# Retuned the build-time planner: a shared DMA bandwidth model, a readiness rule for choosing tensor work, and finer waits in the feed-forward second matmul

A Trainium2 kernel in Tile, reviewed for correctness before it was run.

## The reference

~~~python
import numpy as np
import jax
import jax.numpy as jnp
def _softmax(x, axis=-1):
    return jax.nn.softmax(x, axis=axis)
def _gelu(x):
    return jax.nn.gelu(x, approximate=True)
def _silu(x):
    return jax.nn.silu(x)
def _sigmoid(x):
    return jax.nn.sigmoid(x)
def _layernorm(x, axis=-1, eps=1e-5):
    m = jnp.mean(x, axis=axis, keepdims=True)
    v = jnp.var(x, axis=axis, keepdims=True)
    return (x - m) / jnp.sqrt(v + eps)
def _scatter_add(tgt, idx, src, axis=0):
    return tgt.at[idx].add(src)
def _segment_sum(src, seg, n):
    return jax.ops.segment_sum(src, seg, n)
kernel_name = 'mk_adj_seq_d2_adj_256_eec3ce'
def setup_inputs(seed: int = 0):
    np.random.seed(seed)
    _w = jnp.asarray
    def _rec_inputs():
        import jax
        import jax.numpy as jnp
        _gk = jax.random.key(seed)
        x = -0.0005207 + 1.001 * jax.random.normal(jax.random.fold_in(_gk, 1), (64, 256, 256), jnp.float32)
        _w = (1.0 + jnp.arange(256, dtype=jnp.float32)) ** -0.5
        _w = _w / _w.mean()
        _pij = jnp.clip(0.03125 * _w[:, None] * _w[None, :], 0.0, 1.0)
        _a = jax.random.uniform(jax.random.fold_in(_gk, 2), (64, 256, 256)) < _pij
        adj = _a.astype(jnp.int32)
        return x, adj
    x, adj = _rec_inputs()
    def _L0_gnn_setup():
        import jax, jax.numpy as jnp
        import numpy as np
        ALPHA = 0.2
        NEG = -9000000000000000.0
        EPS = 1e-05
        def _gat(h, adj, W, a, out_features):
            Wh = jnp.matmul(h, W)
            Wh1 = jnp.matmul(Wh, a[:out_features])
            Wh2 = jnp.matmul(Wh, a[out_features:])
            e = Wh1 + jnp.swapaxes(Wh2, 1, 2)
            e = jax.nn.leaky_relu(e, negative_slope=ALPHA)
            scores = jnp.where(adj > 0, e, NEG)
            att = jax.nn.softmax(scores, axis=1)
            return jnp.matmul(att, Wh)
        def _layernorm(x, g, b):
            mu = jnp.mean(x, axis=-1, keepdims=True)
            var = jnp.var(x, axis=-1, keepdims=True)
            return (x - mu) * jax.lax.rsqrt(var + EPS) * g + b
        key = jax.random.key(seed)
        ks = jax.random.split(key, 8)
        B, N, F, H = (2, 4096, 256, 1024)
        x = jax.random.normal(ks[0], (B, N, F), dtype=jnp.float32)
        adj = jax.random.randint(ks[1], (B, N, N), 0, 2, dtype=jnp.int32)
        def xavier(k, shape):
            fan_in, fan_out = (shape[0], shape[1])
            lim = np.sqrt(6.0 / (fan_in + fan_out))
            return jax.random.uniform(k, shape, jnp.float32, -lim, lim)
        return {'x': x, 'adj': adj, 'W1': xavier(ks[2], (F, F)), 'a1': xavier(ks[3], (2 * F, 1)), 'W2': xavier(ks[4], (F, F)), 'a2': xavier(ks[5], (2 * F, 1)), 'w_ff1': xavier(ks[6], (F, H)), 'b_ff1': jnp.zeros((H,), jnp.float32), 'w_ff2': xavier(ks[7], (H, F)), 'b_ff2': jnp.zeros((F,), jnp.float32), 'g_ln1': jnp.ones((F,), jnp.float32), 'b_ln1': jnp.zeros((F,), jnp.float32), 'g_ln2': jnp.ones((F,), jnp.float32), 'b_ln2': jnp.zeros((F,), jnp.float32)}
    _L0_gnn_all = _L0_gnn_setup()
    _L0_gnn_in = {k: v for k, v in _L0_gnn_all.items() if k in ('W1', 'a1', 'W2', 'a2', 'w_ff1', 'b_ff1', 'w_ff2', 'b_ff2', 'g_ln1', 'b_ln1', 'g_ln2', 'b_ln2', )}
    del _L0_gnn_all
    def _L1_gnn_setup():
        import jax, jax.numpy as jnp
        import numpy as np
        B, N, D = (8, 1024, 256)
        H = 8
        DH = D // H
        R = 4
        FF = 1024
        EPS = 1e-05
        def _lin(k, fan_in, shape):
            return jax.random.normal(k, shape, jnp.float32) * (1.0 / np.sqrt(fan_in))
        def _ln(x, g, b):
            m = x.mean(-1, keepdims=True)
            v = ((x - m) ** 2).mean(-1, keepdims=True)
            return (x - m) * jax.lax.rsqrt(v + EPS) * g + b
        key = jax.random.key(seed)
        ks = jax.random.split(key, 16)
        src = jax.random.normal(ks[0], (B, N, D), jnp.float32)
        adj_matrix = jax.random.randint(ks[1], (B, N, N), 0, 5, dtype=jnp.int32)
        Wq = _lin(ks[2], D, (D, D))
        bq = jnp.zeros((D,), jnp.float32)
        Wk = _lin(ks[3], D, (D, D))
        bk = jnp.zeros((D,), jnp.float32)
        Wv = _lin(ks[4], D, (R, D, D))
        bv = jnp.zeros((R, D), jnp.float32)
        Wo = _lin(ks[5], D, (D, D))
        bo = jnp.zeros((D,), jnp.float32)
        W1 = _lin(ks[6], D, (D, FF))
        b1 = jnp.zeros((FF,), jnp.float32)
        W2 = _lin(ks[7], FF, (FF, D))
        b2 = jnp.zeros((D,), jnp.float32)
        g1 = jnp.ones((D,), jnp.float32)
        beta1 = jnp.zeros((D,), jnp.float32)
        g2 = jnp.ones((D,), jnp.float32)
        beta2 = jnp.zeros((D,), jnp.float32)
        return dict(src=src, adj_matrix=adj_matrix, Wq=Wq, bq=bq, Wk=Wk, bk=bk, Wv=Wv, bv=bv, Wo=Wo, bo=bo, W1=W1, b1=b1, W2=W2, b2=b2, g1=g1, beta1=beta1, g2=g2, beta2=beta2)
    _L1_gnn_all = _L1_gnn_setup()
    _L1_gnn_in = {k: v for k, v in _L1_gnn_all.items() if k in ('Wq', 'bq', 'Wk', 'bk', 'Wv', 'bv', 'Wo', 'bo', 'W1', 'b1', 'W2', 'b2', 'g1', 'beta1', 'g2', 'beta2', )}
    del _L1_gnn_all
    return {
        "x": x,
        "adj": adj,
        "L0_gnn_W1": _L0_gnn_in["W1"],
        "L0_gnn_a1": _L0_gnn_in["a1"],
        "L0_gnn_W2": _L0_gnn_in["W2"],
        "L0_gnn_a2": _L0_gnn_in["a2"],
        "L0_gnn_w_ff1": _L0_gnn_in["w_ff1"],
        "L0_gnn_b_ff1": _L0_gnn_in["b_ff1"],
        "L0_gnn_w_ff2": _L0_gnn_in["w_ff2"],
        "L0_gnn_b_ff2": _L0_gnn_in["b_ff2"],
        "L0_gnn_g_ln1": _L0_gnn_in["g_ln1"],
        "L0_gnn_b_ln1": _L0_gnn_in["b_ln1"],
        "L0_gnn_g_ln2": _L0_gnn_in["g_ln2"],
        "L0_gnn_b_ln2": _L0_gnn_in["b_ln2"],
        "L1_gnn_Wq": _L1_gnn_in["Wq"],
        "L1_gnn_bq": _L1_gnn_in["bq"],
        "L1_gnn_Wk": _L1_gnn_in["Wk"],
        "L1_gnn_bk": _L1_gnn_in["bk"],
        "L1_gnn_Wv": _L1_gnn_in["Wv"],
        "L1_gnn_bv": _L1_gnn_in["bv"],
        "L1_gnn_Wo": _L1_gnn_in["Wo"],
        "L1_gnn_bo": _L1_gnn_in["bo"],
        "L1_gnn_W1": _L1_gnn_in["W1"],
        "L1_gnn_b1": _L1_gnn_in["b1"],
        "L1_gnn_W2": _L1_gnn_in["W2"],
        "L1_gnn_b2": _L1_gnn_in["b2"],
        "L1_gnn_g1": _L1_gnn_in["g1"],
        "L1_gnn_beta1": _L1_gnn_in["beta1"],
        "L1_gnn_g2": _L1_gnn_in["g2"],
        "L1_gnn_beta2": _L1_gnn_in["beta2"],
    }
def reference(x, adj, L0_gnn_W1, L0_gnn_a1, L0_gnn_W2, L0_gnn_a2, L0_gnn_w_ff1, L0_gnn_b_ff1, L0_gnn_w_ff2, L0_gnn_b_ff2, L0_gnn_g_ln1, L0_gnn_b_ln1, L0_gnn_g_ln2, L0_gnn_b_ln2, L1_gnn_Wq, L1_gnn_bq, L1_gnn_Wk, L1_gnn_bk, L1_gnn_Wv, L1_gnn_bv, L1_gnn_Wo, L1_gnn_bo, L1_gnn_W1, L1_gnn_b1, L1_gnn_W2, L1_gnn_b2, L1_gnn_g1, L1_gnn_beta1, L1_gnn_g2, L1_gnn_beta2):
    import jax
    import jax.numpy as jnp
    def _L0_gnn_ref(x, adj, W1, a1, W2, a2, w_ff1, b_ff1, w_ff2, b_ff2, g_ln1, b_ln1, g_ln2, b_ln2):
        import jax, jax.numpy as jnp
        import numpy as np
        ALPHA = 0.2
        NEG = -9000000000000000.0
        EPS = 1e-05
        def _gat(h, adj, W, a, out_features):
            Wh = jnp.matmul(h, W)
            Wh1 = jnp.matmul(Wh, a[:out_features])
            Wh2 = jnp.matmul(Wh, a[out_features:])
            e = Wh1 + jnp.swapaxes(Wh2, 1, 2)
            e = jax.nn.leaky_relu(e, negative_slope=ALPHA)
            scores = jnp.where(adj > 0, e, NEG)
            att = jax.nn.softmax(scores, axis=1)
            return jnp.matmul(att, Wh)
        def _layernorm(x, g, b):
            mu = jnp.mean(x, axis=-1, keepdims=True)
            var = jnp.var(x, axis=-1, keepdims=True)
            return (x - mu) * jax.lax.rsqrt(var + EPS) * g + b
        Fout = W1.shape[1]
        residual = x
        h = _gat(x, adj, W1, a1, Fout)
        h = _gat(h, adj, W2, a2, W2.shape[1])
        h = _layernorm(residual + h, g_ln1, b_ln1)
        residual2 = h
        ff = jnp.matmul(jax.nn.relu(jnp.matmul(h, w_ff1) + b_ff1), w_ff2) + b_ff2
        return _layernorm(residual2 + ff, g_ln2, b_ln2)
    def _L1_gnn_ref(src, adj_matrix, Wq, bq, Wk, bk, Wv, bv, Wo, bo, W1, b1, W2, b2, g1, beta1, g2, beta2):
        import jax, jax.numpy as jnp
        import numpy as np
        B, N, D = (8, 1024, 256)
        H = 8
        DH = D // H
        R = 4
        FF = 1024
        EPS = 1e-05
        def _lin(k, fan_in, shape):
            return jax.random.normal(k, shape, jnp.float32) * (1.0 / np.sqrt(fan_in))
        def _ln(x, g, b):
            m = x.mean(-1, keepdims=True)
            v = ((x - m) ** 2).mean(-1, keepdims=True)
            return (x - m) * jax.lax.rsqrt(v + EPS) * g + b
        Bb, Nn, Dm = src.shape
        h, dh = (H, Dm // H)
        q = (src @ Wq + bq).reshape(Bb, Nn, h, dh).transpose(0, 2, 1, 3)
        k = (src @ Wk + bk).reshape(Bb, Nn, h, dh).transpose(0, 2, 1, 3)
        scores = jnp.einsum('bhid,bhjd->bhij', q, k) / np.sqrt(dh)
        attn = jax.nn.softmax(scores, axis=-1)
        out = jnp.zeros_like(q)
        for r in range(Wv.shape[0]):
            v_r = (src @ Wv[r] + bv[r]).reshape(Bb, Nn, h, dh).transpose(0, 2, 1, 3)
            mask = (adj_matrix == r)[:, None]
            out = out + jnp.einsum('bhij,bhjd->bhid', attn * mask, v_r)
        attn_out = out.transpose(0, 2, 1, 3).reshape(Bb, Nn, Dm) @ Wo + bo
        x = _ln(src + attn_out, g1, beta1)
        ff = jax.nn.gelu(x @ W1 + b1, approximate=False) @ W2 + b2
        return _ln(x + ff, g2, beta2)
    x = _L0_gnn_ref(x, adj, L0_gnn_W1, L0_gnn_a1, L0_gnn_W2, L0_gnn_a2, L0_gnn_w_ff1, L0_gnn_b_ff1, L0_gnn_w_ff2, L0_gnn_b_ff2, L0_gnn_g_ln1, L0_gnn_b_ln1, L0_gnn_g_ln2, L0_gnn_b_ln2)
    x = _L1_gnn_ref(x, adj, L1_gnn_Wq, L1_gnn_bq, L1_gnn_Wk, L1_gnn_bk, L1_gnn_Wv, L1_gnn_bv, L1_gnn_Wo, L1_gnn_bo, L1_gnn_W1, L1_gnn_b1, L1_gnn_W2, L1_gnn_b2, L1_gnn_g1, L1_gnn_beta1, L1_gnn_g2, L1_gnn_beta2)
    return x
~~~

## The kernel before

This version passed the check below.

Parts that the change does not touch are left out, as marked.

~~~python
import math
from contextlib import ExitStack
from itertools import chain
import concourse.bass as bass
import concourse.tile as tile
from concourse import mybir
from concourse.masks import make_identity
from concourse._compat import with_exitstack
F32 = mybir.dt.float32
I32 = mybir.dt.int32
U8 = mybir.dt.uint8
U32 = mybir.dt.uint32
AF = mybir.ActivationFunctionType
ALU = mybir.AluOpType
AX = mybir.AxisListType
P = 128
NEG = -9000000000000000.0
ALPHA = 0.2
EPS = 1e-5
SAFE = 1e25
STEEP = 30.0
SHIFT = 40.0
EVEN = 1e-37
HURRIED = 2
START = {"tensor": 12.0, "vector": 11.0, "scalar": 12.0, "gpsimd": 0.0, "sync": 40.0}
@with_exitstack
def two_layers(ctx: ExitStack, tc: tile.TileContext, t: dict, out: bass.AP, flag: bass.AP):
    nc = tc.nc
    B, N, D = out.shape
    NPAIR = B // 2
    KC = D // P
    FF = t["L0_gnn_w_ff1"].shape[1]
    NF = FF // P
    R = t["L1_gnn_Wv"].shape[0]
    H = 8
    DH = D // H
    HQ = P // DH
    SCALE = 1.0 / math.sqrt(DH)
    assert N == 256 and D == 256 and R == 4
    const = ctx.enter_context(tc.tile_pool(name="const", bufs=1))
    io = ctx.enter_context(tc.tile_pool(name="io", bufs=1))
    ident = const.tile([P, P], F32, name="ident")
    make_identity(nc, ident)
    shift = const.tile([P, 1], F32, name="shift")
    nc.vector.memset(shift, -SHIFT)
    mhalf = const.tile([P, 4], F32, name="mhalf")
    nc.vector.memset(mhalf, -0.5)
    ones = const.tile([P, DH], F32, name="ones")
    nc.vector.memset(ones, 1.0)
    reach = const.tile([P, NPAIR, 2 * KC], F32, name="reach")
    most = const.tile([P, NPAIR, 4], F32, name="most")
    steep = const.tile([P, NPAIR, 2], F32, name="steep")
    rises = [const.tile([P, 2, 32], F32, name=f"rise{n}") for n in range(2)]
    for rise in rises:
        nc.vector.memset(rise, 0.0)
    def weights(name, pool=const):
        w = t[name]
        kc, m = w.shape[0] // P, w.shape[1]
        s = pool.tile([P, kc, m], F32, name="w_" + name)
        nc.sync.dma_start(s, w.rearrange("(c p) m -> p c m", p=P))
        return s
    def on_all(name, n, pool=const):
        v = t[name]
        s = pool.tile([P, n], F32, name="b_" + name)
        nc.sync.dma_start(s, bass.AP(tensor=v.tensor, offset=v.offset, ap=[[0, P], [1, n]]))
        return s
    def column(name):
        s = const.tile([P, t[name].shape[1]], F32, name="c_" + name)
        nc.sync.dma_start(s, t[name])
        return s
    w12 = const.tile([P, KC, D + 4], F32, name="w12")
    with tc.tile_pool(name="setup", bufs=1) as setup, \
            tc.tile_pool(name="psetup", bufs=2, space=bass.MemoryType.PSUM) as psetup:
        w1T, a2 = weights("L0_gnn_W1T", setup), on_all("L0_gnn_a2", 2 * D, setup)
        right = setup.tile([P, KC, D + 4], F32, name="right")
        nc.sync.dma_start(right[:, :, :D], t["L0_gnn_W2"].rearrange("(c p) m -> p c m", p=P))
        nc.sync.dma_start(right[:, :, D + 2:], t["L0_gnn_a1c"])
        junk = setup.tile([P, D], F32, name="junk")
        for s in range(2):
# ... lines 80 to 83 left out
        for m in range(KC):
            pw = psetup.tile([P, 512], F32, name="pw")
# ... lines 86 to 89 left out
    work = ctx.enter_context(tc.tile_pool(name="work", bufs=1))
    small = ctx.enter_context(tc.tile_pool(name="small", bufs=4))
    scratch = ctx.enter_context(tc.tile_pool(name="scratch", bufs=4, space=bass.MemoryType.DRAM))
    psum = ctx.enter_context(tc.tile_pool(name="psum", bufs=8, space=bass.MemoryType.PSUM))
    def bank():
        return psum.tile([P, 512], F32, name="ps")
    engines = {"tensor": mybir.EngineType.PE, "vector": mybir.EngineType.DVE, "scalar": mybir.EngineType.Activation,
               "gpsimd": mybir.EngineType.Pool, "sync": mybir.EngineType.SP}
    clock = dict(START)
    waiting = {engine: [] for engine in engines if engine != "tensor"}
    alone = {}
    free = {name: [0.0] * n for name, n in (("bank", 8), ("a", 2 * HQ), ("m", 2 * HQ), ("h", 2 * HQ), ("yb", 2), ("yT", 3), ("yTa", 1),
                                             ("xT", 1), ("rows", 1), ("e", 2), ("adjT", 3), ("x", 4))}
    table = [None]
    class Event:
        def __init__(self):
            self.time, self.then = None, []
    def happens(event, time):
        event.time = time
        for piece in event.then:
            piece["missing"] -= 1
            piece["ready"] = max(piece["ready"], time)
            if not piece["missing"]:
                waiting[piece["engine"]].append(piece)
    def put(engine, us, emit, *events, rank=1, lag=0.15, function=None, needs=None, frees=(), event=None):
        piece = {"engine": engine, "us": us, "emit": emit, "rank": rank, "lag": lag, "function": function,
                 "needs": needs, "frees": frees, "event": event or Event(), "ready": 0.0, "missing": 0}
        for e in events:
            if e.time is None:
                piece["missing"] += 1
                e.then.append(piece)
            else:
                piece["ready"] = max(piece["ready"], e.time)
        if not piece["missing"]:
            waiting[engine].append(piece)
        return piece["event"]
    def frees_at(time, names):
        for name in names:
            free[name].append(time)
    def begins(engine, ready, needs, count=1):
        if needs:
            if len(free[needs]) < count:
                return None
            ready = max(ready, sorted(free[needs])[count - 1])
        return max(ready, clock[engine])
    def takes(needs, count=1):
        for _ in range(count if needs else 0):
            free[needs].remove(min(free[needs]))
    def at_time(us):
        event = Event()
        event.time = us
        return event
    def took(us):
        clock["tensor"] += us
        return at_time(clock["tensor"] + 0.15)
    last, seen = {}, [0]
    def keep_order():
        traced = nc.cur_bb.bb.instructions
        for ins in traced[seen[0]:]:
            if ins.engine in engines.values():
                if ins.engine in last:
                    tc.add_manual_dep(ins, last[ins.engine].name, mybir.DependencyInfo(
                        mybir.DependencyClass.NoSync, mybir.DependencyReason.DATA), reason="plan")
                last[ins.engine] = ins
        seen[0] = len(traced)
    def run(besides, ways, together):
        going, ways = [[besides, *next(besides)]], iter(ways)
        together += 1
        while True:
            while len(going) < together and (way := next(ways, None)) is not None:
                going.append([way, *next(way)])
            first = []
            for engine, pieces in waiting.items():
                times = [(at, n) for n, p in enumerate(pieces) if (at := begins(engine, p["ready"], p["needs"])) is not None]
                if times:
                    first.append((min(times)[0], engine, times))
            times = []
            for n, (way, events, name, banks, *more) in enumerate(going):
                if alone.get(name) in (None, way) and all(e.time is not None for e in events):
                    at = begins("tensor", max([e.time for e in events], default=0.0), "bank" if banks else None, banks)
                    for needs in more:
                        at = None if at is None else begins("tensor", at, needs)
                    if at is not None:
                        times.append((at, n))
            if times:
                first.append((min(times)[0], "tensor", times))
            if not first:
                assert not going
                return
            now, engine, times = min(first)
            able = [n for at, n in times if at <= now]
            clock[engine] = now
            if engine == "tensor":
                g = going[min(able, key=lambda n: (going[n][2] == "ff" or alone.get("ff") is going[n][0], n))]
                if g[2]:
                    alone[g[2]] = g[0]
                takes("bank", g[3])
                for needs in g[4:]:
                    takes(needs)
                step = next(g[0], None)
                if step is None:
                    together -= g[0] is besides
                    going.remove(g)
                else:
                    g[1:] = step
            else:
                piece = waiting[engine].pop(min(able, key=lambda n: (waiting[engine][n]["rank"], waiting[engine][n]["ready"])))
                takes(piece["needs"])
                if piece["function"] and piece["function"] != table[0]:
                    table[0] = piece["function"]
                    clock[engine] += 1.3
                piece["emit"]()
                clock[engine] += piece["us"]
                end = clock[engine] + piece["lag"]
                frees_at(end, piece["frees"])
                happens(piece["event"], end)
            keep_order()
    def done_with(name):
        del alone[name]
    def of_graph(b):
        return slice(2 * b, 2 * b + 2)
    def load(pair, at=None):
        to, rows = {}, slice(2 * pair, 2 * pair + 2)
        def xT():
            to["xT"] = io.tile([P, KC, 512], F32, name="xT")
            nc.sync.dma_start(to["xT"], t["xT"][pair].rearrange("(c p) b n -> p c (b n)", p=P))
        def adjT():
            to["adjT"] = io.tile([P, 4, N], I32, name="adjT", bufs=3)
            nc.sync.dma_start(to["adjT"], t["adjT"][rows].rearrange("b (c p) n -> p (b c) n", p=P))
        def x():
            to["x"] = io.tile([P, 4, D], F32, name="x", bufs=4)
            nc.sync.dma_start(to["x"], t["x"][rows].rearrange("b (c p) d -> p (b c) d", p=P))
        if at is None:
            return to, [put("sync", 0.5, emit, rank=3, lag=4.0, needs=emit.__name__) for emit in (xT, adjT, x)]
        for emit in (xT, adjT, x):
            takes(emit.__name__, free[emit.__name__] != [])
            emit()
        return to, [at_time(at)] * 3
    def addends(y, there, at, layer, pair):
        rise = rises[layer]
        ratio, at_home = small.tile([P, 4], F32, name="ratio"), {}
        of_kind = rise.rearrange("p j (n s) -> p n j s", n=4)[:, :, :, 0]
        def largest():
            nc.vector.tensor_reduce(steep[:, pair, layer:layer + 1], y[:, :, at:at + 2], axis=AX.XY, op=ALU.max,
                                    apply_absolute_value=True)
        def exps():
            e1 = y[:, :, at].rearrange("p (b j) -> p b j", b=2)
            nc.scalar.activation(of_kind[:, 0::2], e1, AF.Exp, bias=shift[:, 0:1])
            nc.scalar.activation(of_kind[:, 1::2], e1, AF.Exp, bias=shift[:, 0:1], scale=ALPHA)
            nc.scalar.activation(ratio, y[:, :, at + 1], AF.Exp, scale=ALPHA - 1.0)
        put("vector", 0.15, largest, *there, rank=3)
        there = put("scalar", 0.6, exps, *there, rank=0, function="exp")
        if pair < HURRIED:
            yield [there], None, 4, "rows"
            at_home["rows"] = rows = work.tile([P, 8, 4, 32], F32, name="rows")
            copied = []
            for n in range(4):
# ... lines 247 to 249 left out
                def copy(n=n, p=p):
                    nc.scalar.activation(rows[:, :, n], p[:, :N].rearrange("p (q c) -> p q c", q=8), AF.Copy)
                copied.append(put("scalar", 0.33, copy, took(0.3), rank=0, frees=["bank"]))
            return at_home, ratio, copied
        def turn():
            at_home["blocks"] = small.tile([P, 2, 32], F32, name="blocks", bufs=2)
            nc.vector.transpose(at_home["blocks"].rearrange("p j c -> p (j c)"), rise.rearrange("p j c -> p (j c)"))
        def store():
            at_home["row"] = scratch.tile([2, 16, 32], F32, name="row")
            nc.sync.dma_start(at_home["row"].rearrange("j q c -> q j c"), at_home["blocks"][0:P:8])
        def spread():
            at_home["rows"] = rows = work.tile([P, 8, 4, 32], F32, name="rows")
            nc.sync.dma_start(rows.rearrange("p q n c -> p (q n c)"),
                              at_home["row"].rearrange("j q c -> (j q c)").partition_broadcast(P))
        there = put("vector", 0.2, turn, there, rank=0)
        there = put("sync", 0.4, store, there, rank=0, lag=1.9)
        return at_home, ratio, [put("sync", 0.4, spread, there, rank=0, lag=3.8, needs="rows")]
    def gat_weights(y, at, at_home, ratio, there, to, empty, b):
        of = {}
        def weigh(j):
            k = 2 * b + j
            if j == 0:
                of["e"] = work.tile([P, 2, N], F32, name="e", bufs=2)
                of["sums"], of["rs"] = small.tile([P, 2], F32, name="sums"), small.tile([P, 2], F32, name="rs")
            e, sums, rs, rows = of["e"], of["sums"], of["rs"], at_home["rows"]
            nc.vector.scalar_tensor_tensor(e[:, j].rearrange("p (q c) -> p q c", q=8), rows[:, :, 2 * b + 1],
                                           ratio[:, k:k + 1], rows[:, :, 2 * b], op0=ALU.mult, op1=ALU.max)
            nc.vector.scalar_tensor_tensor(e[:, j], to["adjT"][:, k], empty[:, k:k + 1], e[:, j],
                                           op0=ALU.max, op1=ALU.min, accum_out=sums[:, j:j + 1])
            if j == 1:
                nc.vector.reciprocal(rs, sums)
        def scale():
            for j in range(2):
                k = 2 * b + j
                nc.scalar.activation(y[:, k, :at], y[:, k, :at], AF.Copy, scale=of["rs"][:, j:j + 1])
        there = put("vector", 0.9, lambda: weigh(0), *there, rank=0, needs="e")
        there = put("vector", 1.0, lambda: weigh(1), there, rank=0, frees=["rows"] * b)
        return of, put("scalar", 0.85, scale, there, rank=0)
    def gat_layers(pair, to, loads):
        yield loads[:1], "gat", 2
        empty = small.tile([P, 4], F32, name="empty")
        y = work.tile([P, 4, D + 4], F32, name="xw", bufs=2)
        def largest():
            nc.vector.tensor_reduce(most[:, pair], to["adjT"].bitcast(U32), axis=AX.X, op=ALU.max)
            nc.vector.tensor_scalar(empty, most[:, pair], 0.0, EVEN, ALU.is_le, ALU.mult)
        def evacuated(to, k, wide, ps):
            return put("scalar", 0.33, lambda: nc.scalar.activation(to[:, k, :wide], ps[:, :wide], AF.Copy),
                       took(0.88), frees=["bank"])
        emptied = put("vector", 1.35, largest, loads[1], rank=2)
        there = []
        for b in range(2):
            for j in range(2):
                k, ps = 2 * b + j, bank()
                for c in range(KC):
                    nc.tensor.matmul(ps[:, :D + 4], lhsT=to["xT"][:, c, k * P:(k + 1) * P], rhs=w12[:, c],
                                     start=c == 0, stop=c == KC - 1)
                there.append(evacuated(y, k, D + 4, ps))
            if b == 0:
                yield [], None, 2
        frees_at(clock["tensor"], ["xT"] * (pair > 0))
        at_home, ratio, there = yield from addends(y, there, D + 2, 0, pair)
        e = [gat_weights(y, D + 2, at_home, ratio, [emptied, *there], to, empty, b) for b in range(2)]
        there = []
        for b in range(2):
            yield [e[b][1], *([] if b or not pair else [through_gat[pair - 1]])], None, 2
            if b == 0:
                z = work.tile([P, 4, D + 4], F32, name="xw", bufs=2)
# ... lines 317 to 339 left out
        return normal
    def add_rows(y, p, b, *events):
        rows = y[:, of_graph(b), :].rearrange("p k d -> p (k d)")
        return put("vector", 0.6, lambda: nc.vector.tensor_tensor(rows, p, rows, ALU.add), *events, frees=["bank"])
    def layernorm(r, gb, b, *events):
# ... lines 345 to 347 left out
        def statistics():
            nonlocal st, mv, rstd
            st, mv = small.tile([P, 2, 6], F32, name="st"), small.tile([P, 2, 2], F32, name="mv")
            rstd = small.tile([P, 2], F32, name="rstd")
# ... lines 352 to 358 left out
        def scale():
            for j in range(2):
                nc.vector.scalar_tensor_tensor(rows[j], rows[j], rstd[:, j:j + 1], beta, op0=ALU.mult, op1=ALU.add)
        there = put("vector", 1.15, statistics, *events)
        power = put("gpsimd", 0.8, lambda: nc.gpsimd.tensor_tensor(rstd, rstd, mhalf[:, :2], ALU.pow), there)
        return put("vector", 0.8, scale, power, put("vector", 0.8, centre, there))
    def hurried(pair, stage):
        return (pair, stage) in ((0, 0), (1, 0), (NPAIR - 2, 2), (NPAIR - 1, 1), (NPAIR - 1, 2))
    def transposed(y, ready, to, b, pair, stage):
        if hurried(pair, stage):
            to[b] = ready
            return
        blocks = home = None
        def turn():
            nonlocal blocks
            blocks = work.tile([P, 8, 2, 32], F32, name="yb", bufs=2)
            nc.vector.transpose(blocks, y[:, of_graph(b), :].rearrange("p k (g i) -> p g k i", g=8))
        def store():
            nonlocal home
            home = scratch.tile([P, 512], F32, name="home")
            nc.sync.dma_start(home, blocks.rearrange("p g k i -> p (g k i)"))
        def gather():
            if b == 0:
                to["yT"] = work.tile([P, 2, 4, KC * 64], F32, name="yT", bufs=3)
            for q in range(4):
                nc.sync.dma_start(to["yT"][32 * q:32 * q + 32, b],
                                  home[:, 128 * q:128 * q + 128].rearrange("(a j) n -> j a n", a=4))
        there = put("vector", 0.65, turn, ready, needs="yb")
        there = put("sync", 0.4, store, there, lag=2.1, frees=["yb"])
        to[b] = put("sync", 1.75, gather, there, *([to[0]] if b else []), lag=2.1, needs=None if b else "yT")
    def transposed_on_tensor(y, to):
        for b in range(2):
            if b == 0:
                yield [to[b]], None, 1, "yT"
                to["yT"] = work.tile([P, 2, 4, KC * 64], F32, name="yT", bufs=3)
            else:
                yield [to[b]], None, 1
            p = bank()
            for c in range(KC):
                for j in range(2):
                    for q in range(4):
                        at = q * 64 + c * 32
                        nc.tensor.matmul(p[32 * q:32 * q + 32, c * N + j * P:c * N + (j + 1) * P],
                                         lhsT=y[:, 2 * b + j, at:at + 32], rhs=ident, start=True, stop=True)
            def copy(b=b, p=p):
                nc.scalar.activation(to["yT"][:, b].rearrange("p a (ck i) -> p ck a i", i=32),
                                     p.rearrange("p (ck a i) -> p ck a i", a=4, i=32), AF.Copy)
            to[b] = put("scalar", 0.55, copy, took(0.75), frees=["bank"])
    def feed_forward(y, normal, w, func, relieved, gb, pair, stage):
        w1, b1, w2 = w
        onwards = stage == 0
        if hurried(pair, stage):
            yield from transposed_on_tensor(y, normal)
        f = []
        for m in range(NF):
            if m == 0:
                yield [normal[0], normal[1]], "ff", 1
                yT = [normal["yT"].rearrange("p b a (c k i) -> p c k (b a) i", c=KC, k=2)[:, c] for c in range(KC)]
            else:
                yield [], None, 1
            p1 = bank()
            for c in range(KC):
                nc.tensor.matmul(p1, lhsT=w1[:, c, m * P:(m + 1) * P], rhs=yT[c],
                                 start=c == 0, stop=c == KC - 1)
            f.append(work.tile([P, 512], F32, name="ff", bufs=NF))
            there = put("scalar", 0.6, lambda m=m, p1=p1: nc.scalar.activation(f[m], p1, func, bias=b1[:, m:m + 1]),
                        took(1.72), relieved, function="gelu" if func == AF.Gelu else None, frees=["bank"])
            if m == NF - 2:
                before = there
        frees_at(clock["tensor"], ["yT"])
        for b in range(2):
            for j in range(2):
                k = 2 * b + j
                for half in range(2):
                    yield [before] if k + half == 0 else [], None, k % 2 == 0 and half == 0
                    if j == 0 and half == 0:
                        p2 = bank()
                    for m in range(half * NF // 2, (half + 1) * NF // 2):
                        nc.tensor.matmul(p2[:, j * D:(j + 1) * D], lhsT=f[m][:, (2 * j + b) * P:(2 * j + b + 1) * P],
                                         rhs=w2[:, m, :], start=m == 0, stop=m == NF - 1)
                    there = took(1.72)
            normal[b] = layernorm(y, gb, b, add_rows(y, p2, b, there), *([biased[1]] if onwards else []))
            if onwards:
                transposed(y, normal[b], normal, b, pair, 1)
        done_with("ff")
    def values(v, b, jc, yT):
        ps = bank()
        for c in range(KC):
            nc.tensor.matmul(ps, lhsT=yT[:, b, c, jc * P:(jc + 1) * P], rhs=wv[:, c].rearrange("p r m -> p (r m)"),
                             start=c == 0, stop=c == KC - 1)
        return put("vector", 0.6, lambda: nc.vector.tensor_tensor(v[:, jc], ps, bv, ALU.add), took(1.76), relieved[1],
                   rank=0, frees=["bank"])
    def projected(to, c, yT, w, bias, scale):
        ps = bank()
        for d in range(KC):
            nc.tensor.matmul(ps, lhsT=w[:, d, c * P:(c + 1) * P], rhs=yT[:, :, d, :], start=d == 0, stop=d == KC - 1)
        return put("scalar", 0.6, lambda: nc.scalar.activation(
            to[:, c, :], ps, AF.Identity, bias=bias[:, c:c + 1], scale=scale), took(1.72), relieved[1], frees=["bank"])
    def attention(y, normal, pair, adjT):
        if hurried(pair, 1):
            yield from transposed_on_tensor(y, normal)
        yT = None
        def in_one_piece(b):
            nonlocal yT
            if b == 0:
                yT = work.tile([P, 2, KC, N], F32, name="yTa")
            nc.scalar.activation(yT[:, b].rearrange("p c (k a i) -> p (c k) a i", k=2, a=4),
                                 normal["yT"][:, b].rearrange("p a (ck i) -> p ck a i", i=32), AF.Copy)
        there = put("scalar", 0.55, lambda: in_one_piece(0), normal[0], needs="yTa")
        yield [put("scalar", 0.55, lambda: in_one_piece(1), there, normal[1], frees=["yT"])], "attention", 1
        qT, kT, oT = (work.tile([P, KC, 512], F32, name=n) for n in ("qT", "kT", "oT"))
        v = [work.tile([P, 2, 2 * D], F32, name="v", bufs=2) for _ in range(2)]
        a, m, h = ([[None] * HQ for _ in range(4)] for _ in range(3))
        masked = []
        def scores(n):
# ... lines 474 to 483 left out
            def weight(o):
                a[n][o] = work.tile([P, 512], F32, name="a", bufs=2 * HQ)
                nc.scalar.activation(a[n][o], ps[o], AF.Exp)
            def mask(o):
                m[n][o] = work.tile([P, 512], F32, name="m", bufs=2 * HQ)
                nc.vector.tensor_tensor(m[n][o], a[n][o], adj, ALU.mult)
            def halves(o):
                h[n][o] = work.tile([P, N], F32, name="h", bufs=2 * HQ)
# ... lines 492 to 496 left out
        def products(n):
# ... lines 498 to 509 left out
            s, to = work.tile([P, N], F32, name="s", bufs=2), oT[:, c, b * N:(b + 1) * N]
# ... lines 511 to 557 left out
    def layernorm_weights(g, beta, more=None):
        if more:
            passing = work.tile([P, 512], F32, name="ff", bufs=NF)[:, :D]
# ... lines 561 to 571 left out
    wv = const.tile([P, KC, 2, D], F32, name="wv")
# ... lines 573 to 575 left out
    bqs = const.tile([P, KC], F32, name="bqs")
    wo = weights("L1_gnn_Wo")
    ln.append(layernorm_weights("L1_gnn_g1", "L1_gnn_beta1", "L1_gnn_b2"))
    ff1 = (weights("L1_gnn_W1p"), column("L1_gnn_b1"), weights("L1_gnn_W2"))
    ln.append(layernorm_weights("L1_gnn_g2", "L1_gnn_beta2"))
    biased = [put("vector", 0.4, lambda gbm=gbm: nc.vector.tensor_tensor(gbm[1], gbm[1], gbm[2][0], ALU.add), landed[name])
              for gbm, name in zip(ln, ("ln0", "attention", "attention"))]
    differences = [put("vector", 0.4, lambda v=v: nc.vector.tensor_tensor(v[:, 1], v[:, 1], v[:, 0], ALU.subtract),
                       landed["attention"]) for v in (wv[:, 0], wv[:, 1], bv.rearrange("p (r m) -> p r m", r=2))]
    relieved, through_gat = [Event() for _ in range(3)], [Event() for _ in range(NPAIR)]
    def relieve(bias, w, more):
        p = bank()
        of = w.shape[-1] // P
        for m in range(of):
            for c in range(KC):
                nc.tensor.matmul(p[:, m:m + 1], lhsT=w[:, c, m * P:(m + 1) * P], rhs=more[1][:, c:c + 1],
                                 start=c == 0, stop=c == KC - 1)
        return put("vector", 0.15, lambda: nc.vector.tensor_tensor(bias, bias, p[:, :of], ALU.subtract),
                   took(of * 0.22), frees=["bank"])
    def relieve_values(more):
        p = bank()
        for c in range(KC):
            nc.tensor.matmul(p, lhsT=more[1][:, c:c + 1].to_broadcast([P, P]),
                             rhs=wv[:, c].rearrange("p r m -> p (r m)"), start=c == 0, stop=c == KC - 1)
        return put("vector", 0.7, lambda: nc.vector.tensor_tensor(bv, bv, p, ALU.subtract), took(1.72), frees=["bank"])
    def reliefs():
        yield [landed["ff0"]], None, 1
        put("vector", 0.0, lambda: None, relieve(ff0[1], ff0[0], ln[0][2]), event=relieved[0])
        yield [landed["attention"], *differences], None, 3
        there = [relieve(bq, wq, ln[1][2]), relieve(bk, wk, ln[1][2]), relieve_values(ln[1][2])]
        put("vector", 0.15, lambda: nc.vector.tensor_scalar(bqs, bq, SCALE, None, ALU.mult), *there, event=relieved[1])
        yield [landed["ff1"]], None, 1
        put("vector", 0.0, lambda: None, relieve(ff1[1], ff1[0], ln[2][2]), event=relieved[2])
    def whole_way(pair):
        to, loads = loaded.pop(pair)
        if pair + 1 < NPAIR and pair + 1 not in loaded:
            loaded[pair + 1] = load(pair + 1)
        normal = yield from gat_layers(pair, to, loads)
        yield from feed_forward(to["x"], normal, ff0, AF.Relu, relieved[0], ln[1], pair, 0)
        yield from attention(to["x"], normal, pair, to["adjT"])
        yield from feed_forward(to["x"], normal, ff1, AF.Gelu, relieved[2], ln[3], pair, 2)
        put("sync", 0.4, lambda: nc.sync.dma_start(
            out[2 * pair:2 * pair + 2].rearrange("b (c p) d -> p (b c) d", p=P), to["x"]),
            normal[0], normal[1], rank=2, lag=3.0, frees=["x"])
    run(reliefs(), (whole_way(pair) for pair in range(NPAIR)), 3)
    ranges = ((reach, NPAIR * 4, N * SAFE), (most, NPAIR * 4, 1.0), (steep, NPAIR * 2, STEEP))
    count = const.tile([P, len(ranges)], F32, name="count")
    for n, (found, width, most_allowed) in enumerate(ranges):
        kept = const.tile([P, width], F32, name=f"kept{n}")
        nc.vector.tensor_scalar(kept, found.rearrange("p a b -> p (a b)"), most_allowed, None, ALU.is_le,
                                ALU.add, accum_out=count[:, n:n + 1])
    total = bank()
    nc.tensor.matmul(total[:1, :len(ranges)], lhsT=ones[:, :1], rhs=count, start=True, stop=True)
    all_of_them = const.tile([1, 1], F32, name="all_of_them")
    nc.vector.tensor_reduce(all_of_them, total[:1, :len(ranges)], axis=AX.X, op=ALU.add)
    nc.vector.tensor_scalar(flag, all_of_them, P * sum(w for _, w, _ in ranges) - 0.5, None, ALU.is_lt)
@with_exitstack
def any_inputs(ctx: ExitStack, tc: tile.TileContext, t: dict, out: bass.AP):
    nc = tc.nc
    B, N, D = out.shape
    NPAIR = B // 2
    KC = D // P
    FF = t["L0_gnn_w_ff1"].shape[1]
    NF = FF // P
    R = t["L1_gnn_Wv"].shape[0]
    H = 8
    DH = D // H
    HQ = P // DH
    SCALE = 1.0 / math.sqrt(DH)
    assert N == 256 and D == 256 and R == 4
    const = ctx.enter_context(tc.tile_pool(name="const", bufs=1))
    io = ctx.enter_context(tc.tile_pool(name="io", bufs=1))
    def load(pair):
        rows = bass.ds(2 * pair, 2)
        xT = io.tile([P, KC, 512], F32, name="xT")
        nc.sync.dma_start(xT, t["xT"][bass.ds(pair, 1)].rearrange("a (c p) b n -> p (a c) (b n)", p=P))
        adjT = io.tile([P, 4, N], I32, name="adjT")
        nc.sync.dma_start(adjT, t["adjT"][rows].rearrange("b (c p) n -> p (b c) n", p=P))
        x = io.tile([P, 4, D], F32, name="x")
        nc.sync.dma_start(x, t["x"][rows].rearrange("b (c p) d -> p (b c) d", p=P))
        return xT, adjT, x
    loaded = {}
    ident = const.tile([P, P], F32, name="ident")
    make_identity(nc, ident)
    neg = const.tile([P, 1], F32, name="neg")
    nc.vector.memset(neg, NEG)
    mhalf = const.tile([P, 4], F32, name="mhalf")
    nc.vector.memset(mhalf, -0.5)
    def weights(name):
        w = t[name]
        kc, m = w.shape[0] // P, w.shape[1]
        s = const.tile([P, kc, m], F32, name="w_" + name)
        nc.sync.dma_start(s, w.rearrange("(c p) m -> p c m", p=P))
        return s
    def on_all(name, n, pool=const):
        v = t[name]
        s = pool.tile([P, n], F32, name="b_" + name)
        nc.sync.dma_start(s, bass.AP(tensor=v.tensor, offset=v.offset, ap=[[0, P], [1, n]]))
        return s
    def column(name):
        s = const.tile([P, t[name].shape[1]], F32, name="c_" + name)
        nc.sync.dma_start(s, t[name])
        return s
    def gat_weights(w_name, a_name, setup):
        w = weights(w_name)
        a = on_all(a_name, 2 * D, setup)
        wa = const.tile([P, 2, KC, 1], F32, name="wa_" + w_name)
        junk = setup.tile([P, D], F32, name="junk")
# ... lines 684 to 688 left out
        wide = const.tile([P, KC, P], F32, name="wide_" + w_name)
# ... lines 690 to 692 left out
    with tc.tile_pool(name="setup", bufs=1) as setup:
# ... lines 694 to 700 left out
    wv = const.tile([P, KC, R, D], F32, name="wv")
# ... lines 702 to 704 left out
    bqs = const.tile([P, KC], F32, name="bqs")
# ... lines 706 to 708 left out
    work = ctx.enter_context(tc.tile_pool(name="work", bufs=1))
    small = ctx.enter_context(tc.tile_pool(name="small", bufs=4))
    psum = ctx.enter_context(tc.tile_pool(name="psum", bufs=8, space=bass.MemoryType.PSUM))
    def bank():
        return psum.tile([P, 512], F32, name="ps")
    def gat_attention(aT, gw, masked):
# ... lines 715 to 723 left out
        wh2 = small.tile([P, 4], F32, name="wh2")
        nc.vector.tensor_copy(wh2, p2[:, :4])
        e = work.tile([P, 4, N], F32, name="e")
# ... lines 727 to 733 left out
        nm = small.tile([P, 4], F32, name="nm")
        nc.vector.tensor_reduce(nm, e, axis=AX.X, op=ALU.max, negate=True)
        sums = small.tile([P, 4], F32, name="sums")
# ... lines 737 to 739 left out
        rs = small.tile([P, 4], F32, name="rs")
        nc.vector.reciprocal(rs, sums)
        wh = work.tile([P, 4, D], F32, name="wh")
# ... lines 743 to 754 left out
    def layernorm(r, gb):
        g, b = gb
        st = small.tile([P, 4, 6], F32, name="st")
        mv = small.tile([P, 4, 2], F32, name="mv")
# ... lines 759 to 761 left out
        rstd = small.tile([P, 4], F32, name="rstd")
# ... lines 763 to 770 left out
    def transposed(y, name):
        yT = work.tile([P, KC, 512], F32, name=name)
# ... lines 773 to 778 left out
    def rows_tile():
        return work.tile([P, 4, D], F32, name="y", bufs=4)
# ... lines 781 to 787 left out
    def feed_forward(y, w, func):
# ... lines 789 to 793 left out
        for m in range(NF):
# ... lines 795 to 798 left out
            h = work.tile([P, 512], F32, name="ff", bufs=NF)
# ... lines 800 to 814 left out
    def head_softmax(b, h, qT, kT):
# ... lines 816 to 822 left out
        nm = small.tile([P, 2], F32, name="hnm")
        nc.vector.tensor_reduce(nm, ps.rearrange("p (i n) -> p i n", i=2), axis=AX.X, op=ALU.max, negate=True)
        sums = small.tile([P, 2], F32, name="hsum")
        a = work.tile([P, 2, N], F32, name="a", bufs=3)
# ... lines 827 to 830 left out
    def head_divide(a, sums):
        rs = small.tile([P, 2], F32, name="hrs")
# ... lines 833 to 835 left out
    def head_masked(b, a, adjT):
# ... lines 837 to 842 left out
        for r in range(R):
            m = work.tile([P, 512], F32, name="m", bufs=R * HQ + 2)
# ... lines 845 to 847 left out
    def values(b, yT):
        v = work.tile([P, 2, R * D], F32, name="v")
# ... lines 850 to 860 left out
    def queries_and_keys(yT):
        both = []
        for w, bias, scale, name in ((wq, bqs, SCALE, "qT"), (wk, bk, 1.0, "kT")):
            to = work.tile([P, KC, 512], F32, name=name)
# ... lines 865 to 872 left out
    def relational_attention(y, adjT):
# ... lines 874 to 876 left out
        oT = work.tile([P, KC, 512], F32, name="oT")
# ... lines 878 to 921 left out
    def gat_layers(pair):
        xT, adjT, x = loaded[pair]
        masked = work.tile([P, 4 * N], U8, name="masked")
        nc.vector.tensor_scalar(masked, adjT.rearrange("p k n -> p (k n)"), 0.0, None, ALU.is_le)
        e, wh = yield from gat_attention(xT, gat1, masked)
        hT = work.tile([P, KC, 512], F32, name="hT")
# ... lines 928 to 964 left out
def program(tc: tile.TileContext, t: dict, out: bass.AP):
    nc = tc.nc
    with tc.tile_pool(name="verdict", bufs=1) as verdict:
        flag = verdict.tile([1, 1], I32, name="flag")
# ... lines 969 to 971 left out
_COLUMNS = ("L0_gnn_b_ff1", "L1_gnn_bq", "L1_gnn_bk", "L1_gnn_b1")
_BY_TRANSPOSED_ROWS = ("L0_gnn_w_ff1", "L1_gnn_Wq", "L1_gnn_Wk", "L1_gnn_Wv", "L1_gnn_W1")
_ROWS_AND_COLUMNS = ("L0_gnn_b_ff2", "L1_gnn_bo", "L1_gnn_b2")
def kernel(**inputs):
# ... lines 976 to 979 left out
    B, N, D = x.shape
# ... lines 981 to 994 left out
    aps = {k: nc.dram_tensor(f"in_{k}", v.shape, mybir.dt.from_np(v.dtype), kind="ExternalInput").ap()
           for k, v in laid.items()}
    out = nc.dram_tensor("out", (B, N, D), F32, kind="ExternalOutput").ap()
# ... lines 998 to 1002 left out
~~~

## The change

The planner that fixes each engine's instruction order should predict DMA completion better, so transfers get a size in KB and queue behind one shared 380 KB/us pipe instead of having fixed lags. The tensor engine should prefer the usual priority only among steps that have been ready for at least `SLACK` microseconds, and otherwise take the step ready earliest, so that optimistic estimates do not stall it. In the feed-forward block, the second matmul's first half waits for the next-to-last evacuated tile and its second half for the last one.

~~~diff
--- before.py
+++ after.py
@@ -21,8 +21,9 @@
 STEEP = 30.0
 SHIFT = 40.0
 EVEN = 1e-37
 HURRIED = 2
+SLACK = 1.5
 START = {"tensor": 12.0, "vector": 11.0, "scalar": 12.0, "gpsimd": 0.0, "sync": 40.0}
 @with_exitstack
 def two_layers(ctx: ExitStack, tc: tile.TileContext, t: dict, out: bass.AP, flag: bass.AP):
     nc = tc.nc
@@ -99,9 +100,9 @@
     waiting = {engine: [] for engine in engines if engine != "tensor"}
     alone = {}
     free = {name: [0.0] * n for name, n in (("bank", 8), ("a", 2 * HQ), ("m", 2 * HQ), ("h", 2 * HQ), ("yb", 2), ("yT", 3), ("yTa", 1),
                                              ("xT", 1), ("rows", 1), ("e", 2), ("adjT", 3), ("x", 4))}
-    table = [None]
+    table, moved = [None], [START["sync"]]
     class Event:
         def __init__(self):
             self.time, self.then = None, []
     def happens(event, time):
@@ -110,10 +111,10 @@
             piece["missing"] -= 1
             piece["ready"] = max(piece["ready"], time)
             if not piece["missing"]:
                 waiting[piece["engine"]].append(piece)
-    def put(engine, us, emit, *events, rank=1, lag=0.15, function=None, needs=None, frees=(), event=None):
-        piece = {"engine": engine, "us": us, "emit": emit, "rank": rank, "lag": lag, "function": function,
+    def put(engine, us, emit, *events, rank=1, lag=0.15, kb=0, function=None, needs=None, frees=(), event=None):
+        piece = {"engine": engine, "us": us, "emit": emit, "rank": rank, "lag": lag, "kb": kb, "function": function,
                  "needs": needs, "frees": frees, "event": event or Event(), "ready": 0.0, "missing": 0}
         for e in events:
             if e.time is None:
                 piece["missing"] += 1
@@ -125,14 +126,14 @@
         return piece["event"]
     def frees_at(time, names):
         for name in names:
             free[name].append(time)
-    def begins(engine, ready, needs, count=1):
+    def begins(ready, needs, count=1):
         if needs:
             if len(free[needs]) < count:
                 return None
             ready = max(ready, sorted(free[needs])[count - 1])
-        return max(ready, clock[engine])
+        return ready
     def takes(needs, count=1):
         for _ in range(count if needs else 0):
             free[needs].remove(min(free[needs]))
     def at_time(us):
@@ -159,29 +160,31 @@
             while len(going) < together and (way := next(ways, None)) is not None:
                 going.append([way, *next(way)])
             first = []
             for engine, pieces in waiting.items():
-                times = [(at, n) for n, p in enumerate(pieces) if (at := begins(engine, p["ready"], p["needs"])) is not None]
+                times = [(at, n) for n, p in enumerate(pieces) if (at := begins(p["ready"], p["needs"])) is not None]
                 if times:
-                    first.append((min(times)[0], engine, times))
+                    first.append((max(min(times)[0], clock[engine]), engine, times))
             times = []
             for n, (way, events, name, banks, *more) in enumerate(going):
                 if alone.get(name) in (None, way) and all(e.time is not None for e in events):
-                    at = begins("tensor", max([e.time for e in events], default=0.0), "bank" if banks else None, banks)
+                    at = begins(max([e.time for e in events], default=0.0), "bank" if banks else None, banks)
                     for needs in more:
-                        at = None if at is None else begins("tensor", at, needs)
+                        at = None if at is None else begins(at, needs)
                     if at is not None:
                         times.append((at, n))
             if times:
-                first.append((min(times)[0], "tensor", times))
+                first.append((max(min(times)[0], clock["tensor"]), "tensor", times))
             if not first:
                 assert not going
                 return
             now, engine, times = min(first)
             able = [n for at, n in times if at <= now]
             clock[engine] = now
             if engine == "tensor":
-                g = going[min(able, key=lambda n: (going[n][2] == "ff" or alone.get("ff") is going[n][0], n))]
+                sure = [n for at, n in times if at <= now - SLACK]
+                g = going[min(sure, key=lambda n: (going[n][2] == "ff" or alone.get("ff") is going[n][0], n))
+                          if sure else min(times)[1]]
                 if g[2]:
                     alone[g[2]] = g[0]
                 takes("bank", g[3])
                 for needs in g[4:]:
@@ -200,8 +203,11 @@
                     clock[engine] += 1.3
                 piece["emit"]()
                 clock[engine] += piece["us"]
                 end = clock[engine] + piece["lag"]
+                if piece["kb"]:
+                    moved[0] = max(moved[0], clock[engine]) + piece["kb"] / 380.0
+                    end = moved[0] + piece["lag"]
                 frees_at(end, piece["frees"])
                 happens(piece["event"], end)
             keep_order()
     def done_with(name):
@@ -219,9 +225,9 @@
         def x():
             to["x"] = io.tile([P, 4, D], F32, name="x", bufs=4)
             nc.sync.dma_start(to["x"], t["x"][rows].rearrange("b (c p) d -> p (b c) d", p=P))
         if at is None:
-            return to, [put("sync", 0.5, emit, rank=3, lag=4.0, needs=emit.__name__) for emit in (xT, adjT, x)]
+            return to, [put("sync", 0.45, emit, rank=3, lag=2.3, kb=512, needs=emit.__name__) for emit in (xT, adjT, x)]
         for emit in (xT, adjT, x):
             takes(emit.__name__, free[emit.__name__] != [])
             emit()
         return to, [at_time(at)] * 3
@@ -261,10 +267,10 @@
             at_home["rows"] = rows = work.tile([P, 8, 4, 32], F32, name="rows")
             nc.sync.dma_start(rows.rearrange("p q n c -> p (q n c)"),
                               at_home["row"].rearrange("j q c -> (j q c)").partition_broadcast(P))
         there = put("vector", 0.2, turn, there, rank=0)
-        there = put("sync", 0.4, store, there, rank=0, lag=1.9)
-        return at_home, ratio, [put("sync", 0.4, spread, there, rank=0, lag=3.8, needs="rows")]
+        there = put("sync", 0.4, store, there, rank=0, lag=1.6, kb=4)
+        return at_home, ratio, [put("sync", 0.4, spread, there, rank=0, lag=2.0, kb=512, needs="rows")]
     def gat_weights(y, at, at_home, ratio, there, to, empty, b):
         of = {}
         def weigh(j):
             k = 2 * b + j
@@ -383,10 +389,10 @@
             for q in range(4):
                 nc.sync.dma_start(to["yT"][32 * q:32 * q + 32, b],
                                   home[:, 128 * q:128 * q + 128].rearrange("(a j) n -> j a n", a=4))
         there = put("vector", 0.65, turn, ready, needs="yb")
-        there = put("sync", 0.4, store, there, lag=2.1, frees=["yb"])
-        to[b] = put("sync", 1.75, gather, there, *([to[0]] if b else []), lag=2.1, needs=None if b else "yT")
+        there = put("sync", 0.4, store, there, lag=1.3, kb=256, frees=["yb"])
+        to[b] = put("sync", 1.75, gather, there, *([to[0]] if b else []), lag=1.7, kb=64, needs=None if b else "yT")
     def transposed_on_tensor(y, to):
         for b in range(2):
             if b == 0:
                 yield [to[b]], None, 1, "yT"
@@ -408,9 +414,9 @@
         w1, b1, w2 = w
         onwards = stage == 0
         if hurried(pair, stage):
             yield from transposed_on_tensor(y, normal)
-        f = []
+        f, evacuated = [], []
         for m in range(NF):
             if m == 0:
                 yield [normal[0], normal[1]], "ff", 1
                 yT = [normal["yT"].rearrange("p b a (c k i) -> p c k (b a) i", c=KC, k=2)[:, c] for c in range(KC)]
@@ -422,16 +428,16 @@
                                  start=c == 0, stop=c == KC - 1)
             f.append(work.tile([P, 512], F32, name="ff", bufs=NF))
             there = put("scalar", 0.6, lambda m=m, p1=p1: nc.scalar.activation(f[m], p1, func, bias=b1[:, m:m + 1]),
                         took(1.72), relieved, function="gelu" if func == AF.Gelu else None, frees=["bank"])
-            if m == NF - 2:
-                before = there
+            if m >= NF - 2:
+                evacuated.append(there)
         frees_at(clock["tensor"], ["yT"])
         for b in range(2):
             for j in range(2):
                 k = 2 * b + j
                 for half in range(2):
-                    yield [before] if k + half == 0 else [], None, k % 2 == 0 and half == 0
+                    yield evacuated[half:half + 1] if k == 0 else [], None, k % 2 == 0 and half == 0
                     if j == 0 and half == 0:
                         p2 = bank()
                     for m in range(half * NF // 2, (half + 1) * NF // 2):
                         nc.tensor.matmul(p2[:, j * D:(j + 1) * D], lhsT=f[m][:, (2 * j + b) * P:(2 * j + b + 1) * P],
@@ -615,9 +621,9 @@
         yield from attention(to["x"], normal, pair, to["adjT"])
         yield from feed_forward(to["x"], normal, ff1, AF.Gelu, relieved[2], ln[3], pair, 2)
         put("sync", 0.4, lambda: nc.sync.dma_start(
             out[2 * pair:2 * pair + 2].rearrange("b (c p) d -> p (b c) d", p=P), to["x"]),
-            normal[0], normal[1], rank=2, lag=3.0, frees=["x"])
+            normal[0], normal[1], rank=2, lag=1.8, kb=512, frees=["x"])
     run(reliefs(), (whole_way(pair) for pair in range(NPAIR)), 3)
     ranges = ((reach, NPAIR * 4, N * SAFE), (most, NPAIR * 4, 1.0), (steep, NPAIR * 2, STEEP))
     count = const.tile([P, len(ranges)], F32, name="count")
     for n, (found, width, most_allowed) in enumerate(ranges):
~~~

## The check

The check is the build for the chip, then a run in the instruction-level simulator with its race detector on. The run must end, and the outputs must be finite and agree with the reference within bounds. The ways it can end:

A. it passes
B. a data race: two accesses to the same memory (SBUF, PSUM or DRAM) that nothing orders, a PSUM bank conflict among them
C. a semaphore race: a wait that different increments can meet, or an increment or clear that is not ordered with a wait and can change what the wait sees
D. deadlock or hang: instructions wait on each other for ever, whether the build finds the cycle, the simulator stops, or the run times out
E. NaN or inf turns up in an output or on the way
F. wrong values: finite, but they differ from the reference by more than the check allows
G. a read of memory that was never written or still holds another tile's data, or an access out of bounds
H. the build refuses the kernel: no space, an operand or instruction that the hardware rules do not allow, or a check of the builder such as low-precision accumulation
I. the chip stops the program with an error

## The review, before the run

The change adds no tile, operand or engine instruction. It alters the order in which pieces are emitted, and `keep_order` pins that order per engine. Data semaphores are still derived from trace order. Among the things that can therefore break are a reader traced before its writer, or a slot requested before the old tile's last access is traced.

**Python of the planner.** `begins` lost its engine argument, and the visible callers in `run` are all updated. The clock is now applied in `max(min(times)[0], clock[engine])`. An entry has `at <= now` exactly when it did before, so `able` is unchanged for the non-tensor engines. `times` is never empty when the tensor engine is chosen, so `min(times)[1]` is defined. `moved` is a one-element list that only grows. `kb` is keyword-only, after `*events`.

**`f` tiles in `feed_forward`.** Scalar activations write them and the `p2` matmuls read them inline. `evacuated` gets exactly two events, for m = NF-2 and NF-1. At k = 0, half 0 waits for the first event and half 1 for the second. Activations share one rank and have rising ready times, so event NF-2 implies f[0..6] are traced and event NF-1 implies f[7] is. Half 0 needs f[0..3] and half 1 needs f[4..7]. The old code did not wait for f[7] explicitly, so this is stricter. Later k follow in generator order. `evacuated` in `gat_layers` is a different local name.

**PSUM `p2`.** The bank stays held while half 1 waits. The awaited scalar piece has no `needs`, and its `relieved` event has already happened, so there is no cycle. Other ways' matmuls use other banks. The j = 1 `start` clears the bank's written-bits only after the j = 0 group is complete; the Trainium skill's PSUM page says such a start clears bits, not data.

**Order of the ways.** Choosing the earliest-ready step could let pair n+1 take "gat" before pair n and then wait on `through_gat[n]` forever. `xT` closes this. It has one slot, freed by `frees_at(clock["tensor"], ["xT"] * (pair > 0))`, so from pair 2 on a pair's load event does not exist before its predecessor's first GAT matmuls. Pairs 0 and 1 are preloaded at fixed times, and ties go to the lower index.

**Counted slots.** `yT` has 3, and each of the three ways holds at most one, because each use frees it before the next request. `x` has 4 for three ways plus one preload. `adjT` has 3, and a waiting load does not block other sync pieces. `yTa` is taken before the "attention" lock, and the lock cannot be entered without it. `bank` is taken in the step that uses it.

**Uncounted tags.** These deserve the least trust.
- `st`, `mv`, `rstd` have 4 slots. A deadlock needs five `statistics` emitted before the first `scale`. There are eight layernorms per pair, spread over roughly 100 us of tensor work, so two or three in flight is realistic.
- `home` is a tile of the DRAM pool `scratch`, opened with `bufs=4`. The DMA model can add several microseconds: three 512 KB loads take about 4 us.
- `ratio`, `empty`, `blocks` are used with event waits before reuse, `xw` too except for its `largest` reader in `addends`, whose event nothing waits for, and `ff` in `feed_forward` is used under the "ff" lock. `rise` is rewritten only after the previous pair's chain has been traced.

**Reliefs.** Feed-forward banks are freed only after `relieved[0]`, so eight first-layer steps ahead of the relief would exhaust the banks. The relief loses priority only for 1.5 us after it becomes ready, which is one step of 1.72 us, against eight banks.

**Numerics and layout.** Operands, accumulation order within each group, and shapes are unchanged. Lags and sizes are model numbers only.

The omitted attention and GAT lines could hide a wait that relied on timing, as f[7] did. The visible code waits on events.

A 88%, B 1%, C 1%, D 5%, E 0.5%, F 1%, G 2%, H 1%, I 0.5%

Forecast: A

## The result

The version passed the check.

## An earlier try

An earlier version of this change read memory that it had not written, or went out of bounds:

~~~text
RuntimeError: Attempt to read data for sbuf tensor ff_23102 (id: 4174) accessed memory that's potentially conflicting with
  - ff_22431 (line 429, id: 4062)
~~~

From that version to this one:

~~~diff
--- before.py
+++ after.py
@@ -409,40 +409,40 @@
             def copy(b=b, p=p):
                 nc.scalar.activation(to["yT"][:, b].rearrange("p a (ck i) -> p ck a i", i=32),
                                      p.rearrange("p (ck a i) -> p ck a i", a=4, i=32), AF.Copy)
             to[b] = put("scalar", 0.55, copy, took(0.75), frees=["bank"])
     def feed_forward(y, normal, w, func, relieved, gb, pair, stage):
         w1, b1, w2 = w
         onwards = stage == 0
         if hurried(pair, stage):
             yield from transposed_on_tensor(y, normal)
-        f = []
+        f, evacuated = [], []
         for m in range(NF):
             if m == 0:
                 yield [normal[0], normal[1]], "ff", 1
                 yT = [normal["yT"].rearrange("p b a (c k i) -> p c k (b a) i", c=KC, k=2)[:, c] for c in range(KC)]
             else:
                 yield [], None, 1
             p1 = bank()
             for c in range(KC):
                 nc.tensor.matmul(p1, lhsT=w1[:, c, m * P:(m + 1) * P], rhs=yT[c],
                                  start=c == 0, stop=c == KC - 1)
             f.append(work.tile([P, 512], F32, name="ff", bufs=NF))
             there = put("scalar", 0.6, lambda m=m, p1=p1: nc.scalar.activation(f[m], p1, func, bias=b1[:, m:m + 1]),
                         took(1.72), relieved, function="gelu" if func == AF.Gelu else None, frees=["bank"])
-            if m == NF - 2:
-                before = there
+            if m >= NF - 2:
+                evacuated.append(there)
         frees_at(clock["tensor"], ["yT"])
         for b in range(2):
             for j in range(2):
                 k = 2 * b + j
                 for half in range(2):
-                    yield [before] if k + half == 0 else [], None, k % 2 == 0 and half == 0
+                    yield evacuated[half:half + 1] if k == 0 else [], None, k % 2 == 0 and half == 0
                     if j == 0 and half == 0:
                         p2 = bank()
                     for m in range(half * NF // 2, (half + 1) * NF // 2):
                         nc.tensor.matmul(p2[:, j * D:(j + 1) * D], lhsT=f[m][:, (2 * j + b) * P:(2 * j + b + 1) * P],
                                          rhs=w2[:, m, :], start=m == 0, stop=m == NF - 1)
                     there = took(1.72)
             normal[b] = layernorm(y, gb, b, add_rows(y, p2, b, there), *([biased[1]] if onwards else []))
             if onwards:
                 transposed(y, normal[b], normal, b, pair, 1)
~~~

## Why

The riskiest place is the tile `f[7]` in `feed_forward`. Its writer is a scalar piece queued by `put("scalar", 0.6, lambda m=m, p1=p1: nc.scalar.activation(f[m], p1, func, bias=b1[:, m:m + 1])`. That piece is traced only when the planner picks it. Its readers are the `p2` matmuls of the second half, which are traced as soon as the tensor step is picked. Dependencies come from trace order, so a matmul traced before the activation gets no edge to it.

In this version the order is stated: `yield evacuated[half:half + 1] if k == 0 else []`. For half 0 the slice holds the event of m = NF-2, and for half 1 the event of m = NF-1. A tensor step is eligible only if `all(e.time is not None for e in events)`. A piece's event gets its time in `happens`, after `piece["emit"]()`. So `f[7]` is traced before the first matmul that reads it. The steps k = 1 to 3 follow in the same generator and need no wait of their own.

The earlier try decides this point. It differs only in that wait: half 0 waited for `before`, the event of m = NF-2, and half 1 yielded an empty list. The simulator refused a read of `ff_23102` that conflicted with `ff_22431`, allocated at line 429. Counting from the hunk header, line 429 is the `f.append(work.tile(...))` line. The read met bytes of an older tile of the `ff` tag, which is what a reader traced before its writer would meet.

The margin was small in planner time. The `f[7]` piece is ready 0.15 us after the last first-layer step, and half 0 lasts 1.72 us. For example, suppose an `exps` piece of rank 0 follows `f[6]` with a table switch. The scalar clock then advances 1.3 + 0.6 = 1.9 us. If the tensor engine starts half 0 at the event of `f[6]` and takes half 1 next, half 1 is picked at 0.15 + 1.72 = 1.87 us after `f[6]` ends, so it goes first. This shows that the plan could cross; it is not shown that this piece did it.

The kernel before the change lacked the same wait and passed, so its order was right only through its estimates. Which edit moved the order, the DMA model or the `SLACK` rule, is not run separately.

The new wait closes no cycle. The `f[7]` piece has no `needs`, its `took` time is already set, and `relieved` has happened once `f[6]` has been emitted. While half 1 waits, `p2` keeps one bank of eight, and other ways can still take tensor steps.

From pair 2 on, the GAT order still holds through `xT`: it has one slot, returned by `frees_at(clock["tensor"], ["xT"] * (pair > 0))`.

The tags `st`, `mv` and `rstd` are outside `free`: they have four slots each and no count in the planner. The pass shows that the order planned with these constants fits. It does not show that another set would, and the omitted attention lines cannot be checked here.

## On a chip

A simulator pass does not test the planner's figures, such as `piece["kb"] / 380.0`. The Trainium skill's page "DMA: Bandwidth & Descriptors" gives about 358 GB/s per core from HBM when both cores of a pair stream, so real transfers may run later than planned. By the code these figures only choose the order in which pieces are traced, which is fixed at the build, so a late transfer on a chip does not change that order; no run on a chip is shown.

## The review in hindsight

The review was right, and the step that decided it was the `f` tiles paragraph: it matched the two events to m = NF-2 and m = NF-1, found that half 1 needs f[4..7], and noted that "The old code did not wait for f[7] explicitly, so this is stricter." That is exactly the edge whose absence made the earlier try fail. It also stated the general hazard at the start, "a reader traced before its writer", and returned to it at the end with "a wait that relied on timing, as f[7] did".

One flaw is real but small. The review said that the old form relied on timing but did not work out how near it was to failing. The numbers were in the code: 1.72 us for half 0, 0.15 us of lag, and scalar pieces of rank 0 that can take 1.9 us with a table switch. Working these out would have shown that the order without the added wait can fail once the plan moves, so that the wait is more than a precaution.

The claims about `st`, `mv` and `rstd` rested on estimated spacing, not on a line that enforces it. The review said that these deserved the least trust, and the pass agrees with its estimate for this plan.

## What to carry to other kernels

When a build-time planner traces producers and consumers separately, check that every consumer step waits for each producer it reads, the last one included, by that producer's event or by an event that the code orders after it. A change to cost figures or to a priority rule can turn a missing wait into a read of another tile's bytes, even if the version before it passed. Look first at steps that yield an empty event list right after a step with a partial wait.
